# A change to a kernel

A Trainium2 kernel in Tile for eight cores. Each change is traced through the code before it is run; then its result is given, and at the end why.

## The kernel

This version passes the check below.

~~~python
import numpy as np
import concourse.bass as bass
from concourse import mybir
BF = mybir.dt.bfloat16
F32 = mybir.dt.float32
AF = mybir.ActivationFunctionType
ALU = mybir.AluOpType
AX = mybir.AxisListType
ALLC = ("core_a", "core_b", "hbm")
GROUPS = [list(range(8))]
BANK = 2048
def input_shard_spec():
    return {
        "x": (None, ("core_a", "core_b"), "hbm", None),
        "L0_tok_pos_emb": (ALLC, None),
        "L0_ffn_W1": (ALLC, None, None),
        "L0_ffn_b1": (ALLC, None),
        "L0_ffn_W2": (ALLC, None, None),
    }
WARM = [18, 0, 9, 12, 0, 0, 3]
def _consts():
    c = np.zeros((128, 18), np.float32)
    p = np.arange(128)
    c[:, 0] = (p // 16) % 2 == 0
    c[:, 1] = (p // 16) % 2 == 1
    c[:, 2:18] = (p[:, None] % 16) == np.arange(16)[None, :]
    return c
def _bf16(v):
    bits = np.array([v], np.float32).view(np.uint32) & np.uint32(0xFFFF0000)
    return float(bits.view(np.float32)[0])
def kernel(tc, ins, outs):
    nc = tc.nc
    ET = mybir.EngineType
    consts = nc.inline_tensor(_consts(), name="consts")
    with tc.sbuf_pool(name="sb", bufs=1) as sb, tc.psum_pool(name="ps", bufs=1) as ps:
        with tc.manual_schedule(engines={ET.PE, ET.Activation, ET.DVE, ET.Pool}):
            _emit(tc, nc, ins, outs, consts, sb, ps)
def _emit(tc, nc, ins, outs, consts, sb, ps):
    def S(name, shape, dt=BF):
        return sb.tile(shape, dt, name=name)
    def P(name, shape, bank, dt=F32):
        return ps.tile(shape, dt, name=name, offset=bank * BANK)
    cst = S("cst", [128, 18], F32)
    ident = S("ident", [128, 128])
    X = S("X", [128, 4, 2, 48])
    Wtok = S("Wtok", [99, 4, 2, 192])
    xT = S("xT", [99, 2, 4, 64])
    Wnat = [S(f"Wnat{i}", [96, 2, 193 if i == 3 else 192]) for i in range(4)]
    WT = [S(f"WT{i}", [97, 2, 192]) for i in range(4)]
    Wr = S("Wr", [128, 2, 8])
    brr = S("brr", [64, 8])
    W1a = S("W1a", [128, 768])
    W1b = S("W1b", [128, 768])
    b1p = S("b1p", [128, 768])
    ones = S("ones", [128, 512])
    W2 = S("W2", [128, 6, 192])
    b2r = S("b2r", [128, 192])
    names = ["L0_attn_Wk", "L0_attn_Wq", "L0_attn_Wv", "L0_attn_Wout"]
    bnames = ["L0_attn_bk", "L0_attn_bq", "L0_attn_bv", "L0_attn_bout"]
    def ldW(i):
        nc.sync.dma_start(out=Wnat[i][:, :, 0:192], in_=ins[names[i]].rearrange("(t p) e -> p t e", p=96))
    nc.sync.dma_start(out=X[:].rearrange("p r w c -> p (r w c)"), in_=ins["x"].rearrange("i (g r) w c -> (i g) (r w c)", g=4))
    ldW(1)
    Wtd = ins["L0_tok_W"].rearrange("(g p r) e -> p g (r e)", g=4, r=2)
    for g in (0, 2):
        nc.sync.dma_start(out=Wtok[0:96, g : g + 2].rearrange("p g r e -> p g (r e)"), in_=Wtd[:, g : g + 2])
    ldW(0)
    ldW(2)
    nc.sync.dma_start(out=cst[:], in_=consts[:, :])
    ldW(3)
    W1d = ins["L0_ffn_W1"][0]
    nc.sync.dma_start(out=W1a[:], in_=W1d[0:128, :])
    nc.sync.dma_start(out=W1b[0:64, :], in_=W1d[128:192, :])
    nc.sync.dma_start(out=W1b[64:128, :], in_=W1d[128:192, :])
    nc.sync.dma_start(out=W2[:], in_=ins["L0_ffn_W2"][0].rearrange("(p k) d -> p k d", k=6))
    C3 = S("C3", [96, 2, 192])
    nc.vector.memset(ident[:], 0.0)
    nc.vector.memset(xT[96:99, 1, 3, :], 1.0)
    nc.gpsimd.affine_select(
        out=ident[:], in_=ident[:], compare_op=ALU.not_equal, fill=1.0, base=0, pattern=[[-1, 128]], channel_multiplier=1
    )
    nc.gpsimd.tensor_copy(
        xT[96:98, 1, 3, :].rearrange("p (w i) -> p w i", w=2), ident[96:98, 96:98].unsqueeze(2).to_broadcast([2, 2, 32])
    )
    nc.gpsimd.dma_start(out=Wtok[96:98, 3, 1, :], in_=ins["L0_tok_pos_emb"][:, :])
    nc.gpsimd.dma_start(out=Wtok[98:99, 3, 1, :], in_=ins["L0_tok_b"][:].unsqueeze(0))
    for i in (1, 0, 2):
        nc.gpsimd.dma_start(out=WT[i][96:97, 1, :], in_=ins[bnames[i]][:].unsqueeze(0))
    hT = S("hT", [97, 2, 64])
    attnT = S("attnT", [97, 2, 64])
    hsA = S("hsA", [128, 64])
    hsB = S("hsB", [128, 64])
    everyA = [S(f"everyA{h}", [128, 8, 32]) for h in range(2)]
    everyB = S("everyB", [128, 8, 64])
    Vx = S("Vx", [128, 6, 4, 17])
    Wx = S("Wx", [128, 480])
    econst = S("econst", [64, 8], F32)
    junk = S("junk", [128, 128])
    nc.vector.memset(junk[:], 0.0)
    dps = [P(f"dp{b}", [128, 128], b) for b in (3, 1, 0, 5)]
    def warm(n, w=0, cols=128):
        for _ in range(n):
            nc.tensor.matmul(dps[w][0:cols], junk[:, 0:cols], junk[:], start=True, stop=True)
    nc.vector.memset(hT[96:97, 1, :], 1.0)
    nc.vector.memset(attnT[96:97, 1, :], 1.0)
    nc.vector.memset(Vx[:], 0.0)
    for g in range(4):
        nc.vector.memset(Vx[32 * g : 32 * g + 32, :, g, 16], 1.0)
    nc.vector.memset(ones[:], 1.0)
    A = S("A", [128, 8, 16])
    nc.vector.memset(A[64:128], 0.0)
    nc.vector.memset(C3[:], -1.0 / 64)
    nc.gpsimd.affine_select(
        out=C3[:], in_=C3[:], compare_op=ALU.not_equal, fill=191.0 / 64, base=0, pattern=[[96, 2], [-1, 192]], channel_multiplier=1
    )
    nc.gpsimd.dma_start(
        out=Wnat[3][:, :, 192:193], in_=ins[bnames[3]].rearrange("(t p o) -> p t o", t=2, o=1), allow_slow_non_contiguous=True
    )
    nc.gpsimd.dma_start(out=Wr[:, 0, :], in_=ins["L0_ffn_Wr"][0:128, :])
    nc.gpsimd.dma_start(out=Wr[0:64, 1, :], in_=ins["L0_ffn_Wr"][128:192, :])
    nc.gpsimd.dma_start(out=brr[:], in_=ins["L0_ffn_br"][:].unsqueeze(0).to_broadcast([64, 8]))
    nc.gpsimd.memset(b1p[:], 0.0)
    nc.gpsimd.dma_start(out=b1p[0:1, :], in_=ins["L0_ffn_b1"][:, :])
    nc.gpsimd.dma_start(out=b2r[:], in_=ins["L0_ffn_b2"][:, :].unsqueeze(1).to_broadcast([8, 16, 192]))
    maskS = cst[0:96, 0:2]
    maskD = cst[0:64, 2:18]
    nc.scalar.preload_act_table_set("exp_and_friends")
    warm(WARM[0])
    X2 = [S(f"X2{w}", [128, 192]) for w in range(2)]
    xps = [P(f"xps{r}", [96, 2, 128], r, BF) for r in range(2)]
    for w in range(2):
        nc.vector.tensor_copy(X2[w][:].rearrange("p (r c) -> p r c", r=4), X[:, :, w, :])
    for r in range(2):
        for w in range(2):
            for c in range(0, 96, 32):
                nc.tensor.transpose(xps[r][c : c + 32, w, :], X2[w][:, r + 2 * c : r + 2 * c + 63 : 2], ident[:])
    for g in (0, 2):
        for r in range(2):
            src = xps[r][:].rearrange("p w (i g) -> p g w i", g=4)[:, g : g + 2]
            dst = xT[0:96, r, g : g + 2].rearrange("p g (w i) -> p g w i", w=2)
            if r == 1:
                nc.scalar.copy(dst, src)
            else:
                nc.vector.tensor_copy(dst, src)
    epsc = S("epsc", [128, 2])
    nc.vector.memset(epsc[:], 0.0)
    for col, left in enumerate((np.sqrt(192 * 9e-5), np.sqrt(192 * 1e-5))):
        for row in (0, 32, 64):
            part = _bf16(left)
            nc.vector.memset(epsc[row : row + 1, col : col + 1], part)
            left -= part
    nc.vector.memset(Wx[:], 0.0)
    nc.vector.memset(econst[:], float(np.e))
    def wtrans(i, tiles):
        for ti in range(2):
            for to in range(2):
                for c in range(0, 96, 32):
                    nc.tensor.transpose(
                        tiles[ti][c : c + 32, to * 96 : to * 96 + 96],
                        Wnat[i][:, to, ti * 96 + c : ti * 96 + c + 32],
                        ident[0:96, 0:96],
                    )
    def kk(t):
        return 96 + t
    wq = P("wq", [96, 2, 192], 6, BF)
    wk = [P(f"wk{i}", [96, 192], 5 + i, BF) for i in range(2)]
    wv = P("wv", [96, 2, 192], 3, BF)
    wo = P("wo", [97, 2, 192], 4)
    wtrans(1, [wq[:, 0], wq[:, 1]])
    nc.scalar.copy(WT[1][0:96], wq[:])
    warm(WARM[1])
    hps = [P("hps0", [96, 64], 2), P("hps1", [96, 64], 7)]
    order = [(g, r) for gg in (0, 2) for r in (0, 1) for g in (gg, gg + 1)]
    def emb(t, i):
        g, r = order[i]
        n = 99 if i == 7 else 96
        for c in range(0, 96, 32):
            nc.tensor.matmul(
                hps[t][c : c + 32, :],
                Wtok[0:n, g, r, t * 96 + c : t * 96 + c + 32],
                xT[0:n, r, g, :],
                start=i == 0,
                stop=i == 7,
            )
    for i in (0, 2, 4):
        for t in range(2):
            emb(t, i)
            emb(t, i + 1)
    for i in (6, 7):
        for t in range(2):
            emb(t, i)
    nc.vector.tensor_copy(hT[0:96, 0, :], hps[0][:])
    nc.scalar.copy(hT[0:96, 1, :], hps[1][:])
    wtrans(0, wk)
    nc.scalar.copy(WT[0][0:96, 0], wk[0][:])
    nc.vector.tensor_copy(WT[0][0:96, 1], wk[1][:])
    kps = [P(f"kps{t}", [96, 64], (0, 2)[t]) for t in range(2)]
    qps = [P(f"qps{t}", [96, 64], (1, 4)[t]) for t in range(2)]
    qTm = [S(f"qTm{t}", [96, 2, 64]) for t in range(2)]
    kT = [S(f"kT{t}", [96, 64]) for t in range(2)]
    def proj(i, dst):
        for to in range(2):
            for t in range(2):
                for c in range(0, 96, 32):
                    nc.tensor.matmul(
                        dst[to][c : c + 32],
                        WT[i][0 : kk(t), t, to * 96 + c : to * 96 + c + 32],
                        hT[0 : kk(t), t, :],
                        start=t == 0,
                        stop=t == 1,
                    )
    proj(1, [qps[0][:], qps[1][:]])
    for t in range(2):
        nc.vector.tensor_tensor(
            out=qTm[t][:],
            in0=qps[t][:].unsqueeze(1).to_broadcast([96, 2, 64]),
            in1=maskS.unsqueeze(2).to_broadcast([96, 2, 64]),
            op=ALU.mult,
        )
    wtrans(2, [wv[:, 0], wv[:, 1]])
    proj(0, [kps[0][:], kps[1][:]])
    for t in range(2):
        nc.scalar.copy(kT[t][:], kps[t][:])
    nc.vector.tensor_copy(WT[2][0:96], wv[:])
    def vproj():
        for hh in range(2):
            for t in range(2):
                nc.tensor.matmul(
                    vps[64 * hh : 64 * hh + 64, :],
                    hT[0 : kk(t), t, :],
                    WT[2][0 : kk(t), t, hh * 96 : hh * 96 + 96],
                    start=t == 0,
                    stop=t == 1,
                )
    vps = P("vps", [128, 96], 2)
    rps = P("rps", [64, 193], 3)
    sps = P("sps", [128, 3, 512], 5)
    for hh in range(2):
        for w in range(2):
            g = 2 * hh + w
            for j in range(3):
                for p in range(2):
                    nc.tensor.matmul(
                        sps[32 * g : 32 * g + 32, j, 32 * p : 32 * p + 32],
                        qTm[hh][32 * j : 32 * j + 32, p, 32 * w : 32 * w + 32],
                        kT[hh][32 * j : 32 * j + 32, 32 * w : 32 * w + 32],
                        start=True,
                        stop=True,
                    )
    vproj()
    for t in range(2):
        nc.tensor.matmul(rps[:, 0:192], hT[0:96, t, :], C3[:, t, :], start=t == 0, stop=False)
    nc.tensor.matmul(rps[:, 192:193], ones[:, 0:64], epsc[:, 0:1], start=False, stop=False)
    for ti in range(2):
        for to in range(2):
            nc.tensor.matmul(
                wo[:, ti, :], Wnat[3][:, to, ti * 96 : ti * 96 + 97], C3[:, to, :], start=to == 0, stop=to == 1
            )
    sview = sps[:, :, 0:64].rearrange("p j (s k) -> p s j k", s=2)
    smax = [S(f"smax{i}", [128, 3], F32) for i in range(2)]
    sd = [S(f"sd{i}", [128, 3, 32], F32) for i in range(2)]
    E = [S(f"E{i}", [128, 96]) for i in range(2)]
    PT = [S(f"PT{i}", [128, 96]) for i in range(2)]
    avp = [P(f"avp{i}", [96, 4, 17], i) for i in range(2)]
    rec = [S(f"rec{i}", [96, 4], F32) for i in range(2)]
    an = S("an", [96, 4, 2, 16])
    def vcopy(g):
        nc.scalar.copy(Vx[32 * g : 32 * g + 32, :, g, 0:16], vps[32 * g : 32 * g + 32, :].rearrange("p (h d) -> p h d", d=16))
    for i in range(2):
        nc.vector.tensor_reduce(out=smax[i][:], in_=sview[:, i], axis=AX.X, op=ALU.max)
    for i in range(2):
        nc.vector.tensor_tensor(
            out=sd[i][:], in0=sview[:, i], in1=smax[i][:].unsqueeze(2).to_broadcast([128, 3, 32]), op=ALU.subtract
        )
    for g in range(3):
        vcopy(g)
    for i in range(2):
        nc.scalar.activation(E[i][:], sd[i][:].rearrange("p j k -> p (j k)"), AF.Exp, scale=0.25)
    vcopy(3)
    nc.scalar.copy(WT[3][:], wo[:])
    nc.scalar.preload_act_table_set("sqrt_and_friends")
    warm(WARM[2], 1)
    for i in range(2):
        nc.vector.transpose(PT[i][:], E[i][:])
    for i in range(2):
        for j in range(3):
            nc.tensor.matmul(
                avp[i][32 * j : 32 * j + 32], PT[i][:, 32 * j : 32 * j + 32], Vx[:, 2 * j + i, :, :], start=True, stop=True
            )
    warm(WARM[3], 3)
    for i in range(2):
        nc.vector.reciprocal(rec[i][:], avp[i][:, :, 16])
    for i in range(2):
        nc.vector.tensor_tensor(
            out=an[:, :, i, :], in0=avp[i][:, :, 0:16], in1=rec[i][:].unsqueeze(2).to_broadcast([96, 4, 16]), op=ALU.mult
        )
    for t in range(2):
        nc.vector.transpose(attnT[0:96, t, :], an[:, 2 * t : 2 * t + 2].rearrange("p g s d -> p (g s d)"))
    for t in range(2):
        for c in (0, 32):
            nc.tensor.matmul(
                rps[c : c + 32, 0:192], attnT[0 : kk(t), t, c : c + 32], WT[3][0 : kk(t), t, :], start=False, stop=t == 1
            )
    fps = [P(f"fps{k}", [128, 512], (4, 5, 6, 7, 2, 3)[k]) for k in range(6)]
    b1v = b1p[:].rearrange("d (p k) -> d k p", k=6)
    def bias(k):
        nc.tensor.matmul(fps[k][:], b1v[:, k, :], ones[:], start=True, stop=False)
    for k in range(4):
        bias(k)
    warm(WARM[4], 3)
    def rstd_of(src, cent, nm):
        sq = S("sq" + nm, [64, 193])
        ss = S("ss" + nm, [64, 1], F32)
        std = S("std" + nm, [64, 1], F32)
        rstd = S("rstd" + nm, [64, 1], F32)
        nc.scalar.activation(sq[:], src, AF.Square, accum_out=ss[:])
        nc.scalar.activation(std[:], ss[:], AF.Sqrt, scale=1.0 / 192)
        nc.vector.tensor_copy(cent, src[:, 0:192])
        nc.vector.reciprocal(rstd[:], std[:])
        return rstd
    rc = S("rc", [64, 192])
    rstd = rstd_of(rps[:], rc[:], "a")
    dg = S("dg", [64, 64])
    nc.vector.tensor_scalar(out=dg[:], in0=ident[0:64, 0:64], scalar1=rstd[:], scalar2=None, op0=ALU.mult)
    tpA = P("tpA", [128, 64], 1)
    tpB = P("tpB", [128, 64], 0)
    nc.tensor.matmul(tpA[:], rc[:, 0:128], dg[:], start=True, stop=True)
    nc.tensor.matmul(tpB[0:64, :], rc[:, 128:192], dg[:], start=True, stop=True)
    nc.tensor.matmul(tpB[64:128, :], rc[:, 128:192], dg[:], start=True, stop=True)
    nc.scalar.copy(hsA[:], tpA[:])
    nc.vector.tensor_copy(hsB[:], tpB[:])
    nc.scalar.preload_act_table_set("gelu_apprx_tanh_and_others")
    with tc.collective(
        replica_groups=GROUPS, shared_outs=[everyA[0][:], everyA[1][:], everyB[:]], sems=3, stream="x"
    ) as cc:
        for i, (e, h) in enumerate(((everyA[0], hsA[:, 0:32]), (everyA[1], hsA[:, 32:64]), (everyB, hsB[:]))):
            inc = cc.remote_dma_broadcast_einops(e[:], h, remote_sem=cc.sems[i], repeat="R p f -> S p R f")
        for i, e in enumerate((everyA[0], everyA[1], everyB)):
            cc.wait_inc(cc.sems[i], inc, acquire=[e[:]])
    w2m = S("w2m", [128, 7], F32)
    W2c = S("W2c", [128, 6, 192])
    b2c = S("b2c", [128, 192])
    nc.vector.reduce_sum(w2m[:, 0:3], W2[:, 0:3], axis=AX.X)
    bias(4)
    bias(5)
    warm(WARM[5], 2)
    lps = P("lps", [64, 8], 1)
    nc.tensor.matmul(lps[:], hsA[:], Wr[:, 0, :], start=True, stop=False)
    nc.tensor.matmul(lps[:], hsB[0:64, :], Wr[0:64, 1, :], start=False, stop=True)
    warm(WARM[6], 2)
    lg = S("lg", [64, 8], F32)
    top = S("top", [64, 8], F32)
    ld = S("ld", [64, 8], F32)
    ee = S("ee", [64, 8], F32)
    esum = S("esum", [64, 1], F32)
    erec = S("erec", [64, 1], F32)
    gm = S("gm", [64, 8], F32)
    nc.vector.tensor_tensor(out=lg[:], in0=lps[:], in1=brr[:], op=ALU.add)
    nc.vector.max(top[:], lg[:])
    nc.vector.tensor_scalar(out=ld[:], in0=lg[:], scalar1=top[:, 0:1], scalar2=None, op0=ALU.subtract)
    nc.gpsimd.tensor_tensor(out=ee[:], in0=econst[:], in1=ld[:], op=ALU.pow)
    nc.vector.reduce_sum(w2m[:, 3:6], W2[:, 3:6], axis=AX.X)
    nc.vector.reduce_sum(w2m[:, 6:7], b2r[:], axis=AX.X)
    nc.vector.tensor_scalar(out=w2m[:], in0=w2m[:], scalar1=1.0 / 192, scalar2=None, op0=ALU.mult)
    for k in range(6):
        nc.vector.tensor_scalar(out=W2c[:, k, :], in0=W2[:, k, :], scalar1=w2m[:, k : k + 1], scalar2=None, op0=ALU.subtract)
    nc.vector.reduce_sum(esum[:], ee[:], axis=AX.X)
    nc.vector.reciprocal(erec[:], esum[:])
    nc.vector.scalar_tensor_tensor(out=gm[:], in0=lg[:], scalar=top[:, 1:2], in1=ee[:], op0=ALU.is_ge, op1=ALU.mult)
    nc.vector.scalar_tensor_tensor(
        out=A[0:64],
        in0=gm[:].unsqueeze(2).to_broadcast([64, 8, 16]),
        scalar=erec[:],
        in1=maskD.unsqueeze(1).to_broadcast([64, 8, 16]),
        op0=ALU.mult,
        op1=ALU.mult,
    )
    nc.vector.tensor_scalar(out=b2c[:], in0=b2r[:], scalar1=w2m[:, 6:7], scalar2=None, op0=ALU.subtract)
    Wf = S("Wf", [128, 64])
    dgp = S("dgp", [64, 64])
    nc.vector.tensor_copy(
        dgp[:].rearrange("p (h w a) -> p w h a", h=2, w=2), dg[:].rearrange("p (w h a) -> p w h a", w=2, h=2)
    )
    hid = S("hid", [128, 6, 512])
    pieces = ((0, 1), (2,), (3,))
    ysb = [S(f"ysb{i}", [128, len(p), 192]) for i, p in enumerate(pieces)]
    z = [S(f"z{i}", [128, len(p), 192]) for i, p in enumerate(pieces)]
    where = {m: (i, p.index(m)) for i, p in enumerate(pieces) for m in p}
    yps = [P(f"yps{m}", [128, 192], (0, 1, 4, 5)[m]) for m in range(4)]
    W1av = W1a[:].rearrange("d (p k) -> d k p", k=6)
    W1bv = W1b[:].rearrange("d (p k) -> d k p", k=6)
    def passA(k, h):
        nc.tensor.matmul(
            fps[k][:].rearrange("p (s w i) -> p s w i", s=8, w=2)[:, :, h, :], W1av[:, k, :], everyA[h][:], start=False, stop=k >= 2 and h == 1
        )
    def passB(pr):
        for i in range(2):
            h = slice(64 * i, 64 * i + 64)
            nc.tensor.matmul(fps[2 * pr + i][:], W1bv[h, 2 * pr + i, :], everyB[h], start=False, stop=pr == 0)
    def gelu(k):
        nc.scalar.activation(
            hid[:, k, :].rearrange("p (m s a) -> p s m a", m=4, s=8),
            fps[k][:].rearrange("p (s m a) -> p s m a", s=8, m=4),
            AF.Gelu_apprx_tanh,
        )
    def ffn2(k, ms=range(4)):
        for m in ms:
            nc.tensor.matmul(yps[m][:], hid[:, k, m * 128 : m * 128 + 128], W2c[:, k, :], start=k == 0, stop=k == 5)
    for h in range(2):
        for k in range(2):
            passA(k, h)
    passB(0)
    gelu(0)
    gelu(1)
    passB(1)
    passB(2)
    for k in (2, 3, 4):
        passA(k, 0)
        passA(k, 1)
        gelu(k)
    ffn2(0)
    passA(5, 0)
    passA(5, 1)
    gelu(5)
    ffn2(1)
    ffn2(2)
    wps2 = P("wps2", [128, 128], 6)
    nc.tensor.matmul(wps2[:, 0:64], A[:].rearrange("p r a -> p (r a)"), ident[:, 0:64], start=True, stop=True)
    nc.vector.tensor_copy(
        Wf[:].rearrange("p (h w a) -> p w h a", h=2, w=2), wps2[:, 0:64].rearrange("p (w h a) -> p w h a", w=2, h=2)
    )
    for lo, x, src in ((0, 240, wps2[:, 0:96]), (96, 48, wps2[:, 16:48])):
        nc.vector.tensor_copy(
            Wx[:, lo : lo + 2 * x].rearrange("p (m x) -> p m x", m=2)[:, :, 0:16],
            src.rearrange("p (m x) -> p m x", m=2)[:, :, 0:16],
        )
    for m in range(4):
        for k in (3, 4, 5):
            ffn2(k, [m])
        i, o = where[m]
        if m % 2 == 0:
            nc.vector.tensor_copy(ysb[i][:, o, :], yps[m][:])
        else:
            nc.scalar.copy(ysb[i][:, o, :], yps[m][:])
    nc.scalar.preload_act_table_set("sqrt_and_friends")
    cps = P("cps", [64, 193], 7)
    nc.tensor.matmul(cps[:, 0:192], dgp[:], rc[:], start=True, stop=False)
    nc.tensor.matmul(cps[:, 192:193], ones[:, 0:64], epsc[:, 1:2], start=False, stop=False)
    nc.tensor.matmul(cps[:, 0:192], Wf[:], b2c[:], start=False, stop=False)
    with tc.collective(replica_groups=GROUPS, shared_outs=[t[:] for t in z], sems=len(pieces), stream="x") as cc:
        for i in range(len(pieces)):
            inc = cc.remote_dma_broadcast_einops(
                z[i][:], ysb[i][:], remote_sem=cc.sems[i], rearrange="R (S a) m c -> S (R a) m c"
            )
        for i in range(len(pieces)):
            cc.wait_inc(cc.sems[i], inc, acquire=[z[i][:]])
    for m in range(4):
        i, o = where[m]
        nc.tensor.matmul(cps[:, 0:192], Wx[:, 64 * m : 64 * m + 64], z[i][:, o, :], start=False, stop=m == 3)
    cent = S("cent", [64, 192])
    rstd2 = rstd_of(cps[:], cent[:], "b")
    fin = S("fin", [64, 192])
    nc.vector.tensor_scalar(out=fin[:], in0=cent[:], scalar1=rstd2[:], scalar2=None, op0=ALU.mult)
    outr = [S(f"outr{h}", [16, 8, 2, 192]) for h in range(2)]
    with tc.collective(replica_groups=GROUPS, shared_outs=[outr[0][:], outr[1][:]], sems=2, stream="x") as cc:
        for h in range(2):
            inc = cc.remote_dma_broadcast_einops(
                outr[h][:], fin[32 * h : 32 * h + 32, :], remote_sem=cc.sems[h], repeat="R (w p) f -> S p R w f", sizes={"w": 2}
            )
        for h in range(2):
            cc.wait_inc(cc.sems[h], inc, acquire=[outr[h][:]])
    for h in range(2):
        nc.sync.dma_start(
            out=outs[0][16 * h : 16 * h + 16].rearrange("i n d -> i (n d)"), in_=outr[h][:].rearrange("p r w f -> p (r w f)")
        )
~~~

## The check

Each version is built for the chip and then run in the instruction-level simulator with its race detector on. The run must end, and the outputs must be finite and agree with the reference within bounds. A version can fail by a data race, a semaphore race, a deadlock, NaN or inf, wrong values, a read of memory that it has not written, or a refusal by the build. The simulator fills memory that was never written with NaN and refuses most reads of bytes that still belong to an earlier tile. Tile gives a tile its slot at its first write; tiles of one tag take their slots in the order in which the code first writes them, while other ready work may be reordered; a deadlock over slots is found when the kernel is built.

## Change 1, to the kernel above

~~~diff
--- before.py
+++ after.py
@@ -76,14 +76,14 @@
     C3 = S("C3", [96, 2, 192])
     nc.vector.memset(ident[:], 0.0)
     nc.vector.memset(xT[96:99, 1, 3, :], 1.0)
+    nc.gpsimd.dma_start(out=Wtok[96:98, 3, 1, :], in_=ins["L0_tok_pos_emb"][:, :])
+    nc.gpsimd.dma_start(out=Wtok[98:99, 3, 1, :], in_=ins["L0_tok_b"][:].unsqueeze(0))
     nc.gpsimd.affine_select(
         out=ident[:], in_=ident[:], compare_op=ALU.not_equal, fill=1.0, base=0, pattern=[[-1, 128]], channel_multiplier=1
     )
     nc.gpsimd.tensor_copy(
         xT[96:98, 1, 3, :].rearrange("p (w i) -> p w i", w=2), ident[96:98, 96:98].unsqueeze(2).to_broadcast([2, 2, 32])
     )
-    nc.gpsimd.dma_start(out=Wtok[96:98, 3, 1, :], in_=ins["L0_tok_pos_emb"][:, :])
-    nc.gpsimd.dma_start(out=Wtok[98:99, 3, 1, :], in_=ins["L0_tok_b"][:].unsqueeze(0))
     for i in (1, 0, 2):
         nc.gpsimd.dma_start(out=WT[i][96:97, 1, :], in_=ins[bnames[i]][:].unsqueeze(0))
     hT = S("hT", [97, 2, 64])
@@ -116,11 +116,11 @@
     nc.gpsimd.dma_start(
         out=Wnat[3][:, :, 192:193], in_=ins[bnames[3]].rearrange("(t p o) -> p t o", t=2, o=1), allow_slow_non_contiguous=True
     )
-    nc.gpsimd.dma_start(out=Wr[:, 0, :], in_=ins["L0_ffn_Wr"][0:128, :])
-    nc.gpsimd.dma_start(out=Wr[0:64, 1, :], in_=ins["L0_ffn_Wr"][128:192, :])
-    nc.gpsimd.dma_start(out=brr[:], in_=ins["L0_ffn_br"][:].unsqueeze(0).to_broadcast([64, 8]))
     nc.gpsimd.memset(b1p[:], 0.0)
-    nc.gpsimd.dma_start(out=b1p[0:1, :], in_=ins["L0_ffn_b1"][:, :])
+    nc.sync.dma_start(out=b1p[0:1, :], in_=ins["L0_ffn_b1"][:, :])
+    nc.sync.dma_start(out=Wr[:, 0, :], in_=ins["L0_ffn_Wr"][0:128, :])
+    nc.sync.dma_start(out=Wr[0:64, 1, :], in_=ins["L0_ffn_Wr"][128:192, :])
+    nc.sync.dma_start(out=brr[:], in_=ins["L0_ffn_br"][:].unsqueeze(0).to_broadcast([64, 8]))
     nc.gpsimd.dma_start(out=b2r[:], in_=ins["L0_ffn_b2"][:, :].unsqueeze(1).to_broadcast([8, 16, 192]))
     maskS = cst[0:96, 0:2]
     maskD = cst[0:64, 2:18]
@@ -151,6 +151,16 @@
             left -= part
     nc.vector.memset(Wx[:], 0.0)
     nc.vector.memset(econst[:], float(np.e))
+    def wtrans32(i, tiles):
+        for ti in range(2):
+            for to in range(2):
+                for c in range(0, 96, 32):
+                    for a in range(0, 96, 32):
+                        nc.tensor.transpose(
+                            tiles[ti][c : c + 32, to * 96 + a : to * 96 + a + 32],
+                            Wnat[i][a : a + 32, to, ti * 96 + c : ti * 96 + c + 32],
+                            ident[a : a + 32, a : a + 32],
+                        )
     def wtrans(i, tiles):
         for ti in range(2):
             for to in range(2):
@@ -191,7 +201,7 @@
             emb(t, i)
     nc.vector.tensor_copy(hT[0:96, 0, :], hps[0][:])
     nc.scalar.copy(hT[0:96, 1, :], hps[1][:])
-    wtrans(0, wk)
+    wtrans32(0, wk)
     nc.scalar.copy(WT[0][0:96, 0], wk[0][:])
     nc.vector.tensor_copy(WT[0][0:96, 1], wk[1][:])
     kps = [P(f"kps{t}", [96, 64], (0, 2)[t]) for t in range(2)]
@@ -217,8 +227,8 @@
             in1=maskS.unsqueeze(2).to_broadcast([96, 2, 64]),
             op=ALU.mult,
         )
+    proj(0, [kps[0][:], kps[1][:]])
     wtrans(2, [wv[:, 0], wv[:, 1]])
-    proj(0, [kps[0][:], kps[1][:]])
     for t in range(2):
         nc.scalar.copy(kT[t][:], kps[t][:])
     nc.vector.tensor_copy(WT[2][0:96], wv[:])
~~~

### Trace

1. Hunks in order.
 - Hunk 1: the two Pool DMAs into `Wtok[96:98, 3, 1, :]` and `Wtok[98:99, 3, 1, :]` move above the `affine_select` on `ident` and the Pool copy into `xT[96:98, 1, 3, :]`.
 - Hunk 2: the loads of `Wr` (two), `brr` and `b1p[0:1]` move from `nc.gpsimd` to `nc.sync`, after `nc.gpsimd.memset(b1p[:], 0.0)`.
 - Hunk 3: a new helper `wtrans32` with an extra loop over `a`.
 - Hunk 4: `wtrans(0, wk)` becomes `wtrans32(0, wk)`; it touches `wk[0]` (bank 5), `wk[1]` (bank 6), `Wnat[0]` and `ident`.
 - Hunk 5: `proj(0, ...)` (banks 0 and 2) now precedes `wtrans(2, ...)` (bank 3) on the TensorE.

2. Hunk 1: does any moved DMA read or overwrite something touched by the two instructions it passes? The DMAs write `Wtok` partitions 96 to 98, at `g = 3`, `r = 1`. The bulk loads write `Wtok[0:96, ...]`, which are other partitions. The passed instructions touch `ident` and `xT` only. The first reader of those rows is `emb(t, 7)`, where `order[7]` is (3, 1) and `n = 99`. It comes much later and depends on the DMAs through the tile `Wtok`. The order swap touches no shared byte.

3. Hunk 2, ordering: `b1p` is cleared on Pool over all 128 partitions, then row 0 is loaded by an SP DMA. That is a write after write across engines, on one tile, traced in program order, so Tile adds a wait for the memset. `b1p` is read by `bias(k)` through `b1v`, after both. `Wr[:, 0, :]` and `Wr[0:64, 1, :]` are read by the two `lps` matmuls, whose operands are `Wr[:, 0, :]` and `Wr[0:64, 1, :]`. `Wr[64:128, 1, :]` stays unwritten and unread. `brr` is read in the `lg` add, after its load.

4. Hunk 2, could SP hang behind the `b1p` wait? The memset on Pool follows `affine_select` on `C3`, which needs the DVE memset of `C3`, which depends on no TensorE or SP work. Pool's earlier instructions need `ident`'s and `xT`'s memsets on DVE. None waits for a load that SP issues after `b1p`; the loads of `X`, `Wnat`, `Wtok`, `W1a`, `W2` are written earlier in the code. There is no cycle.

5. Hunk 2, legality: HWDGE takes no cast and no accumulate; the Trainium skill's page "DMA: Bandwidth & Descriptors" ties a cast to the GpSimd path. The tiles are bf16, and the dtype of `L0_ffn_Wr`, `L0_ffn_br` and `L0_ffn_b1` is not printed. `x`, `L0_ffn_W1` and `L0_ffn_W2` go through `nc.sync` into bf16 tiles, which suggests bf16 inputs, but the three dtypes are not shown. The `brr` broadcast repeats its source only, which that page allows.

6. Hunk 5: does `proj(0)` before `wtrans(2)` meet an unfinished bank or a cycle? `kps[0]` is in bank 0, formerly `xps[0]`, whose last reader is the copy into `xT`, earlier. `kps[1]` is in bank 2, formerly `hps[0]`, read by the `hT` copy, earlier. `proj(0)` needs `WT[0]`, copied by ScalarE and DVE just after `wtrans32`, and bias row `WT[0][96:97, 1]`. DVE's order is the `hT` copy, the `WT[0]` copy, the two `qTm` products, the `WT[2]` copy. The `qTm` products wait for `proj(1)`, which still precedes `proj(0)`. `WT[2]` waits for `wtrans(2)`, which follows `proj(0)`. Every wait points back in program order, so nothing circles.

7. Hunks 3 and 4, values: does `wtrans32` fill the same elements? For `ti = 0, to = 0, c = 0, a = 0` the input is `Wnat[0][0:32, 0, 0:32]` and the output is `wk[0][0:32, 0:32]`. For `a = 32` the input is rows 32 to 63 and the output columns 32 to 63; for `a = 64`, columns 64 to 95. The middle trip `ti = 0, to = 1, c = 32, a = 32` reads `Wnat[0][32:64, 1, 32:64]` and writes `wk[0][32:64, 128:160]`. The last, `ti = 1, to = 1, c = 64, a = 64`, writes `wk[1][64:96, 160:192]` from `Wnat[0][64:96, 1, 160:192]`. The three column blocks replace one 96-wide transpose, and 36 calls cover 2 × 96 × 192. The diagonal block `ident[a:a+32, a:a+32]` is a 32 × 32 identity on the same partitions as the input.

8. Legality of each call: starts 0, 32, 64 are valid row and column tile positions, and output dtype equals input dtype. The output byte offset is 2 × (to × 96 + a), a multiple of 64, with 32 elements per run, so each 2-byte pair fills an aligned word. `wk[1]` reuses bank 6 after `wq`, whose reader `nc.scalar.copy(WT[1][0:96], wq[:])` is earlier and tracked.

9. Which PE tiles write which bank at once? In `wtrans` each transpose takes 96 partitions from 0, so all calls span the same rows and differ only in column tile. In `wtrans32` the contraction is 32 rows starting at `a`, so the row tile is 0, 32 or 64. For fixed `ti`, `to`, `c`, the three consecutive calls keep partitions `c : c + 32` and the bank of `wk[ti]`. With `ti = 0, c = 0`: row tile 0 writes bank 5 quadrant 0, then row tile 32 writes bank 5 quadrant 0, then row tile 64 the same.

10. Does anything order those writes? They are all TensorE instructions on one tile, with disjoint columns. The Trainium skill's page "TensorE: Matmul & The Clock Gate" states that matmuls in different row groups run concurrently, starting about 4 ns apart. Its PSUM page states that different row tiles cannot access one bank at the same time, that software must synchronise them, and that two such writes of one tiling mode into one bank × quadrant raise a collision. Disjoint columns do not help there, since a bank × quadrant collides whatever the address. Tile gives two TensorE instructions queue order only, which is stated to be insufficient exactly across row tiles. No wait or other engine's work stands between `a = 0` and `a = 32`.

11. Do other lines show such a pattern safely? The score matmuls read rows `32 * j` but write `sps[..., j, ...]`, one bank per `j` (5, 6, 7). `passB` reads rows 64 × i into `fps[2 * pr + i]`, a separate bank per `i`. The two `tpB` matmuls share rows 0 to 63. Each row tile there keeps its own bank. `wtrans32` breaks that: bank 5 takes three row tiles, and bank 6 likewise.

12. Weighing: hunks 1 and 5 close, hunk 2 closes apart from input dtypes that are not printed, and the transposed values are right. The remaining fault is the overlap of the first three transposes into bank 5, quadrant 0, unordered across row tiles, on every schedule since the TensorE order is fixed. The forecast is a PSUM bank conflict reported as a race at `wtrans32(0, wk)`. The doubt is whether the detector models concurrency of row tiles for transposes.

Verdict before the run: it fails with a data race (chance of passing: 20 in 100).

### Result

The version failed with a data race.

~~~text
concourse.bass_interp.WorkerRaceCondition: Worker process crashed during simulation: 1 (exit code 1), 2 (exit code 1), 3 (exit code 1), 4 (exit code 1), 5 (exit code 1), 6 (exit code 1), 7 (exit code 1), 8 (exit code 1)
Worker 1 raised bass_rust.PsumBankConflict: PSUM bank conflict (core 0): PE WRITE(wk0_236) and the earlier PE WRITE(wk0_236) both use PSUM bank 5, partitions 0-31, and nothing orders them: the earlier instruction is PE instruction #182 and engine PE is only synchronized with PE instructions through #60. PSUM collision: two Tensor Engine matmuls from different row tiles (stationary operands at SBUF partitions 0 and 32, tiling mode 32x32) write the same PSUM bank quadrant (partitions 0-31 and 0-31) without ordering. The PE array runs different row tiles of one tiling mode concurrently; on trn2 t [cut]
Prior Instruction I-305 :  PE Matmult out=[dt.bfloat16@wk0_236_set:[[192, 32], [1, 32]]] in=[dt.bfloat16@ident_103_set:[[128, 32], [1, 32]], dt.bfloat16@Wnat0_107_set:[[384, 32], [1, 32]]] start_tensor_calc=True stop_tensor_calc=True is_transpose=True tile_size=(32, 32) tile_position=(0, 0) ldweights=False  layer=timed_kernel
Current Instruction I-306 :  PE Matmult out=[dt.bfloat16@wk0_236_set+32:[[192, 32], [1, 32]]] in=[dt.bfloat16@ident_103_set+4128:[[128, 32], [1, 32]], dt.bfloat16@Wnat0_107_set+12288:[[384, 32], [1, 32]]] start_tensor_calc=True stop_tensor_calc=True is_transpose=True tile_size=(32, 32) tile_position=(32, 0) ldweights=False  layer=timed_kernel
Prior Instruction Traceback:
File "kernel.py", line 37, in kernel
_emit(tc, nc, ins, outs, consts, sb, ps)
File "kernel.py", line 204, in _emit
wtrans32(0, wk)
File "kernel.py", line 159, in wtrans32
nc.tensor.transpose(
~~~

## Trying a fix

Steps 9 and 10 found this fault: I-305 (`a = 0`, row tile 0) and I-306 (`a = 32`) write `wk0`, bank 5, partitions 0-31, as PE #182 and its successor, synchronised only through #60. Each row tile needs its own bank, as `sps` gives; the message is cut.

~~~diff
--- before.py
+++ after.py
@@ -158,5 +158,5 @@
                     for a in range(0, 96, 32):
                         nc.tensor.transpose(
-                            tiles[ti][c : c + 32, to * 96 + a : to * 96 + a + 32],
+                            tiles[a // 32][c : c + 32, ti, to, :],
                             Wnat[i][a : a + 32, to, ti * 96 + c : ti * 96 + c + 32],
                             ident[a : a + 32, a : a + 32],
@@ -174,5 +174,5 @@
         return 96 + t
     wq = P("wq", [96, 2, 192], 6, BF)
-    wk = [P(f"wk{i}", [96, 192], 5 + i, BF) for i in range(2)]
+    wk = [P(f"wk{i}", [96, 2, 2, 32], 5 + i, BF) for i in range(3)]
     wv = P("wv", [96, 2, 192], 3, BF)
     wo = P("wo", [97, 2, 192], 4)
@@ -203,6 +203,8 @@
     nc.scalar.copy(hT[0:96, 1, :], hps[1][:])
     wtrans32(0, wk)
-    nc.scalar.copy(WT[0][0:96, 0], wk[0][:])
-    nc.vector.tensor_copy(WT[0][0:96, 1], wk[1][:])
+    WT0v = WT[0][0:96].rearrange("p t (o a x) -> p t o a x", o=2, a=3)
+    nc.scalar.copy(WT0v[:, :, :, 0], wk[0][:])
+    nc.vector.tensor_copy(WT0v[:, :, :, 1], wk[1][:])
+    nc.vector.tensor_copy(WT0v[:, :, :, 2], wk[2][:])
     kps = [P(f"kps{t}", [96, 64], (0, 2)[t]) for t in range(2)]
     qps = [P(f"qps{t}", [96, 64], (1, 4)[t]) for t in range(2)]
~~~

Row tiles 0, 32 and 64 now write banks 5, 6 and 7, 256 bytes per partition each. Bank 7 adds a wait for the `hT` copy of `hps[1]`, which is earlier, and `sps` waits for all three copies. The 36 blocks still fill `WT[0][0:96]`, with columns `to * 96 + a` onward. The remaining risks are the interleaved four-dimensional copy views and an input dtype that a moved load would have to cast; both look small. Chance of passing: 88 in 100.

The patched version passed the check.

The run confirms that one bank per row tile clears the conflict; the patched version was not run on a chip. The patch cures the fault and keeps all five hunks, the 32 × 32 transposes included. It gives up the two-bank layout: one more PSUM copy, and bank 7's transposes wait for the `hT` copy from `hps[1]`. No other place needs mending.

## Why change 1 failed

The deciding rule stands in the message and in the Trainium skill's PSUM page: different row tiles of one tiling mode run concurrently and may not write one bank × quadrant unordered. Before the change, `wtrans` protected these lines: its operands always start at partition 0, so one row position served every write.

A chip would probably be harmed too: the PSUM page measured such matmul writes raising error 1004 at 4 or more fp32 columns, or silently wrong sums at 1-2 columns. These transposes on a chip: not run.

The trace in hindsight. The forecast was right, and steps 9 and 10 decided it. Recounted: 2 × 2 × 3 × 3 = 36 calls, and 36 × 32 × 32 = 36864 = 2 × 96 × 192. Step 12's doubt whether the detector covers transposes is settled: the message shows `is_transpose=True`. Step 5 rested on dtypes that are not printed; the patched version keeps the SP loads of `Wr`, `brr` and `b1p` and passes, so the build and simulator accept them. The moved DMAs and the earlier `proj(0, ...)` also stay in the patched version.

To carry over. When a matmul or transpose is split along its contraction partitions, list row tile, tiling mode, bank and quadrant of each piece: pieces of one tiling mode whose operands start at different row tiles and that would write one bank × quadrant need separate banks, or a wait or an explicit drain between them, even with disjoint columns.
